# A change to a kernel

A Trainium2 kernel in raw Bass. Each change is traced through the code before it is run; then its result is given, and at the end why.

## The inputs

The reference program's inputs, by name, type and shape:

~~~text
x: float32 [2, 256, 64, 64]
L0_conv_gn_scale: float32 [256]
L0_conv_gn_bias: float32 [256]
L0_conv_w_qkv: float32 [768, 256]
L0_conv_b_qkv: float32 [768]
L0_conv_w_proj: float32 [256, 256]
L0_conv_b_proj: float32 [256]
L1_conv_bn1_g: float32 [256]
L1_conv_bn1_b: float32 [256]
L1_conv_qkv_dw: float32 [256, 1, 3, 3]
L1_conv_qkv_pw: float32 [768, 256]
L1_conv_rel_table: float32 [961, 8]
L1_conv_nq_g: float32 [8, 32]
L1_conv_nq_b: float32 [8, 32]
L1_conv_nk_g: float32 [8, 32]
L1_conv_nk_b: float32 [8, 32]
L1_conv_out_dw: float32 [256, 1, 3, 3]
L1_conv_out_pw: float32 [256, 256]
L1_conv_bn2_g: float32 [256]
L1_conv_bn2_b: float32 [256]
L1_conv_mlp_w: float32 [256, 256]
L2_conv_Wq: float32 [128, 256]
L2_conv_bq: float32 [128]
L2_conv_Wk: float32 [128, 256]
L2_conv_bk: float32 [128]
L2_conv_Wv: float32 [128, 256]
L2_conv_bv: float32 [128]
L2_conv_Wcat: float32 [1, 256]
L2_conv_Wexp: float32 [256, 128]
L2_conv_bexp: float32 [256]
L3_conv_gamma: float32 [256]
L3_conv_beta: float32 [256]
~~~

## The kernel

This version passes the check below. Parts that the changes do not touch are left out, as marked.

~~~python
from contextlib import ExitStack
import concourse.bass as bass
from concourse import mybir
F32 = mybir.dt.float32
BF16 = mybir.dt.bfloat16
U32 = mybir.dt.uint32
ALU = mybir.AluOpType
ACT = mybir.ActivationFunctionType
AX = mybir.AxisListType
ds = bass.ds
P = 128
B, C, IMG = 2, 256, 64
HW = IMG * IMG
KT = C // P
TB = 512
NTB = HW // TB
NH, DH = 4, 64
QKV = 3 * DH
V_COL = 2 * DH * NH
EPS_GN = 1e-5
GROUP0 = C // 32
SCALE0 = 1.0 / DH ** 0.5
NPAIR = HW // (2 * P)
POOL_PAIRS = 12
DVE_PAIRS = NPAIR - POOL_PAIRS
NBUF = 4
SUBS = TB // P
UNITS = SUBS * NTB
PER_SLOT = 3
# ... lines 30 to 36 left out
SLOTS = unit_slots()
LAST_UNIT_SLOT = max(j for j in range(NPAIR) if SLOTS[j])
assert SLOTS[LAST_UNIT_SLOT][-1] == UNITS - 1 and LAST_UNIT_SLOT + 2 < NPAIR
TURN_SLOT = LAST_UNIT_SLOT + 2
assert TURN_SLOT <= NPAIR - 2
SUM_SLOT = 2
PROJ_SLOTS = (5, 7)
assert max(PROJ_SLOTS) < TURN_SLOT
HEADS1, RS = 8, 16
D1 = C // HEADS1
NKEY = RS * RS
JT = NKEY // P
REP = IMG // RS
TABLE = 2 * RS - 1
ROWS = TB // IMG
PAD = IMG + 2
TAPS = [(dy, dx) for dy in range(3) for dx in range(3)]
PE_TAPS = 3
DVE_TAPS = len(TAPS) - PE_TAPS
EPS_BN = 1e-5
EPS_LN = 1e-6
RATIO = (IMG - 1) / (RS - 1)
PERIOD = 5
PERIOD_ROWS = int(PERIOD * RATIO)
GROUPS = RS // PERIOD
assert PERIOD_ROWS == PERIOD * RATIO and GROUPS * PERIOD + 1 == RS and GROUPS * PERIOD_ROWS + 1 == IMG
E2 = C // 2
NSEL = C // 32
EPS_L3 = 1e-5
BIAS_RUN = (RS - 1) * TABLE + RS + (P // RS) * TABLE
VEC_NAMES = {"gn_scale": KT, "gn_bias": KT, "b_qk": NH, "b_v": KT, "b_proj": KT,
             "bn1_g": KT, "bn1_b": KT, "dw1": KT * 9, "dw2": KT * 9, "nq_g": KT, "nq_b": KT, "bn2_g": KT,
             "bn2_b": KT, "bexp": KT, "bq": 1, "bk": 1, "bv": 1, "wq_c": 1, "wk_c": 1, "gamma": KT, "beta": KT}
VEC, NVEC = {}, 0
# ... lines 71 to 73 left out
ARENA_WORDS = 36200
# ... lines 75 to 77 left out
def build(nc, x, w_qkv_t, w_proj_t, vectors, w1_t, w_out_t, mlp_t, k_norm, rel_table, w2_qk, w2_v_t, w2_exp_t, out):
    ctx = ExitStack()
    with ctx:
        def sb(name, shape, dt=F32):
            return ctx.enter_context(nc.sbuf_tensor(name, shape, dt))
        def sem(name):
            return ctx.enter_context(nc.semaphore(name))
        X = sb("X", [P, B, KT, HW])
        vec = sb("vec", [P, NVEC])
        ident = sb("ident", [P, P])
        ones = sb("ones", [P, P])
# ... lines 89 to 91 left out
        def col(name, k=0, n=1):
            return vec[:, VEC[name] + k:VEC[name] + k + n]
        arena = sb("arena", [P, ARENA_WORDS])
        def carver(start, end):
            at = [start]
            def take(shape, dt=F32):
                n = 1
                for d in shape[1:]:
                    n *= d
                words = (n + 1) // 2 if dt == BF16 else n
                assert at[0] + words <= end, (at, words, end)
                tile = arena[0:shape[0], at[0]:at[0] + words]
                at[0] += words
                if dt != F32:
                    tile = tile.bitcast(dt)[:, 0:n]
                if len(shape) > 2:
                    names = " ".join("abcdef"[:len(shape) - 1])
                    tile = tile.rearrange(f"p ({names}) -> p {names}",
                                          **{c: d for c, d in zip("abcdef", shape[1:])})
                return tile
            return take
        early = carver(0, ARENA_WORDS)
        late = carver(0, ARENA_WORDS)
        Y = early([P, KT, HW])
        qk_hi = early([P, HW], BF16)
        qk_lo = early([P, HW], BF16)
        q_hh = early([P, HW], BF16)
        k_hl = early([P, HW], BF16)
        q_lm = early([DH + 2, HW], BF16)
        k_h1 = early([DH + 2, HW], BF16)
        v_sb = early([P, HW // P, DH])
        prob = early([P, NBUF, 2, TB])
        acc_pool = early([P, 2, TB])
        acc_dve = early([P, 2, TB])
        pool_total = early([P, TB])
        total = early([P, TB])
        inv_total = early([P, TB])
        o_raw = early([P, TB])
        o_norm = early([P, TB])
        wqkv = early([P, KT, NH * QKV])
        wproj = early([P, KT, C])
        wproj2 = early([P, NH, C])
        w_head = early([P, KT, QKV])
        wp_head = early([P, C])
        b_head = early([P, 1])
# ... lines 137 to 141 left out
        b_out = early([P, KT])
        part_max = early([P, SUBS, NTB])
        neg_max = early([P, SUBS])
        max_hi = early([SUBS, P], BF16)
        max_lo = early([SUBS, P], BF16)
        H = late([P, KT, PAD, PAD])
        Z = late([P, KT, HW])
        w1 = late([P, KT, 3 * C])
# ... lines 150 to 208 left out
        st = [ctx.enter_context(nc.psum_tensor(f"st{i}", [P, 2, TB], F32)) for i in range(2)]
        mx = [ctx.enter_context(nc.psum_tensor(f"mx{i}", [P, TB], F32)) for i in range(2)]
        pvo = ctx.enter_context(nc.psum_tensor("pvo", [P, TB], F32))
        misc = ctx.enter_context(nc.psum_tensor("misc", [P, TB], F32))
        bank = [st[0][:, 0, :], st[0][:, 1, :], st[1][:, 0, :], st[1][:, 1, :], mx[0][:, :], mx[1][:, :],
                pvo[:, :], misc[:, :]]
        consts_ready = sem("consts_ready")
        x_loaded = [sem(f"x_loaded{b}") for b in range(B)]
        weights_loaded = sem("weights_loaded")
        pool_chain = sem("pool_chain")
        dve_chain = sem("dve_chain")
# ... lines 220 to 231 left out
        qk_ready = sem("qk_ready")
        hi_done = sem("hi_done")
        lo_done = sem("lo_done")
        v_ready = sem("v_ready")
        v_copied = sem("v_copied")
        qk_placed = sem("qk_placed")
        mx_ready = sem("mx_ready")
        mx_free = sem("mx_free")
        neg_max_ready = sem("neg_max_ready")
        max_turned = sem("max_turned")
        max_hi_ready = sem("max_hi_ready")
        max_row_ready = sem("max_row_ready")
        max_placed = sem("max_placed")
        st_ready = sem("st_ready")
        exp_done = sem("exp_done")
        pv_done = sem("pv_done")
        pool_sums = sem("pool_sums")
        dve_sums = sem("dve_sums")
        pool_total_ready = sem("pool_total_ready")
        dve_folded = sem("dve_folded")
        total_ready = sem("total_ready")
        total_spread = sem("total_spread")
        inv_ready = sem("inv_ready")
        o_copied = sem("o_copied")
        o_norm_ready = sem("o_norm_ready")
        proj_ready = sem("proj_ready")
        y_added = sem("y_added")
# ... lines 259 to 322 left out
        def exps(g, j):
            return g * NPAIR + (j + 1)
        def pvs(g, j):
            return g * NPAIR + (j + 1 + NBUF)
        def pool_summed(g, j):
            return g * POOL_PAIRS + (POOL_PAIRS + j + 1)
        def dve_summed(g, j):
            return g * DVE_PAIRS + (DVE_PAIRS + j + 1)
        def convs(n, i):
            return (i + n * NTB) * KT
        def conv_steps(n, i):
            return (i + n * NTB) * (KT * (DVE_TAPS - 1))
# ... lines 335 to 338 left out
        def _(sp):
            sp.dma_start(vec[:, :], vectors).then_inc(weights_loaded, 16)
            for b in range(B):
                for k in range(KT):
                    sp.dma_start(X[:, b, k, :], x_t[b, :, k, :]).then_inc(x_loaded[b], 16)
                if b == 0:
                    sp.dma_start(wqkv[:, :, :], w_qkv_t.rearrange("(k p) o -> p k o", p=P)).then_inc(weights_loaded, 16)
                    sp.dma_start(wproj[:, :, :], w_proj_t.rearrange("(k p) o -> p k o", p=P)).then_inc(weights_loaded, 16)
                    for half in range(2):
                        sp.dma_start(wproj2[half * DH:(half + 1) * DH, :, :],
                                     w_proj_t.rearrange("(h d) o -> d h o", d=DH)).then_inc(weights_loaded, 16)
            def place_qk(hh):
                sp.wait_ge(hi_done, hh * NTB + NTB)
                sp.wait_ge(lo_done, hh * NTB + NTB)
                for dst, src in ((q_hh[0:DH, :], qk_hi[0:DH, :]), (q_hh[DH:P, :], qk_hi[0:DH, :]),
                                 (k_hl[0:DH, :], qk_hi[DH:P, :]), (k_hl[DH:P, :], qk_lo[DH:P, :]),
                                 (k_h1[0:DH, :], qk_hi[DH:P, :]), (q_lm[0:DH, :], qk_lo[0:DH, :])):
                    sp.dma_start(dst, src).then_inc(qk_placed, 16)
            def place_max(g, tb):
                sp.wait_ge(max_row_ready, g + 1)
                cols = ds(tb * TB, TB)
                sp.dma_start(q_lm[DH:DH + 1, cols], max_hi[:, :]).then_inc(max_placed, 16)
                sp.dma_start(q_lm[DH + 1:DH + 2, cols], max_lo[:, :]).then_inc(max_placed, 16)
            def load_weights():
                for dst, src in ((w1, w1_t), (w_out, w_out_t), (w_mlp, mlp_t), (w2v, w2_v_t)):
                    sp.dma_start(dst[:, :, :], src.rearrange("(k p) o -> p k o", p=P)).then_inc(weights1_loaded, 16)
                sp.dma_start(k_gb[:, :, :], k_norm).then_inc(weights1_loaded, 16)
                sp.dma_start(w2q[:, :, :], w2_qk).then_inc(weights1_loaded, 16)
                sp.dma_start(w2e[:, :], w2_exp_t).then_inc(weights1_loaded, 16)
            def load_table():
                for r in range(P // RS):
                    first = rel_table[:, r * TABLE:r * TABLE + BIAS_RUN]
                    src = bass.AP(first.tensor, first.offset, [[1, RS], [TABLE * TABLE, HEADS1], [1, BIAS_RUN]])
                    sp.dma_start(table[r * RS:(r + 1) * RS, :, 0:BIAS_RUN], src).then_inc(table_loaded, 16)
            def store_out():
                for b in range(B):
                    for k in range(KT):
                        sp.wait_ge(out_ready[k], b + 1)
                        sp.dma_start(out_t[b, :, k, :], X[:, b, k, :]).then_inc(stored, 16)
                sp.wait_ge(stored, 16 * B * KT)
            for b in range(B):
                with sp.Fori(0, NH) as h:
                    hh = h + b * NH
                    place_qk(hh)
                    with sp.Fori(0, NTB) as tb:
                        place_max(hh * NTB + tb, tb)
            sp.wait_ge(layer0_done, B)
            load_weights()
            load_table()
            store_out()
        @block.gpsimd
        def _(pool):
            pool.memset(eps[:, 0:1], EPS_BN).then_inc(consts_ready, 1)
            pool.memset(eps[:, 1:2], EPS_LN).then_inc(consts_ready, 1)
            pool.memset(ones[:, :], 1.0).then_inc(consts_ready, 1)
            pool.memset(ident[:, :], 0.0).then_inc(pool_chain, 1)
            pool.memset(mean8[:, :], 1.0 / GROUP0).then_inc(pool_chain, 1)
            pool.memset(mean32[:, :], 1.0 / 32).then_inc(pool_chain, 1)
            pool.wait_ge(pool_chain, 3)
            pool.affine_select(out=ident[:, :], in_=ident[:, :], compare_op=ALU.not_equal, fill=1.0,
                               base=0, pattern=[[-1, P]], channel_multiplier=1).then_inc(consts_ready, 1)
            chain = 3
            for m, n in ((mean8, GROUP0), (mean32, 32)):
                blocks = m[:, :].rearrange("p (a c) -> p a c", c=n)
                pool.affine_select(out=blocks, in_=blocks, compare_op=ALU.is_ge, fill=0.0, base=0,
                                   pattern=[[-n, P // n], [0, n]], channel_multiplier=1).then_inc(pool_chain, 1)
                chain += 1
                pool.wait_ge(pool_chain, chain)
                pool.affine_select(out=blocks, in_=blocks, compare_op=ALU.is_ge, fill=0.0, base=n - 1,
                                   pattern=[[n, P // n], [0, n]], channel_multiplier=-1).then_inc(consts_ready, 1)
            def later_constants():
                pool.wait_ge(consts_ready, 7)
                for n, name in enumerate(("dw1", "dw2")):
                    for k in range(KT):
                        for t in range(PE_TAPS):
                            pool.tensor_scalar(diag[:, n, k, t, :], ident[:, :], col(name, k * 9 + t), 0.0,
                                               ALU.mult, ALU.add).then_inc(diag_ready, 1)
                pool.iota(count[:, :], pattern=[[1, C]], base=0, channel_multiplier=0,
                          allow_small_or_imprecise_dtypes=True).then_inc(diag_ready, 1)
# ... lines 418 to 446 left out
        def _(act):
            def attention_layer():
                def prepare(hh):
                    act.wait_ge(head_w_ready, hh + 1)
                    for i in range(NTB):
                        act.wait_ge(qk_ready, hh * NTB + (i + 1))
                        act.activation(qk_hi[:, i * TB:(i + 1) * TB], st[i // 2 % 2][:, i % 2, :], ACT.Identity,
                                       bias=b_head[:, 0:1]).then_inc(hi_done, 1)
                        act.wait_ge(v_ready, hh * NTB + (i + 1))
                        act.activation(v_sb[:, SUBS * i:SUBS * (i + 1), :],
                                       mx[i % 2][:, 0:SUBS * DH].rearrange("p (s d) -> p s d", d=DH),
                                       ACT.Copy).then_inc(v_copied, 1)
                def copy_out(g):
                    act.wait_ge(pv_done, pvs(g, NPAIR - 1))
                    act.activation(o_raw[:, :], pvo[:, :], ACT.Copy).then_inc(o_copied, 1)
                def step(g, tail):
                    for j in range(NPAIR):
                        act.wait_ge(st_ready, exps(g, j))
                        act.wait_ge(pv_done, g * NPAIR + (j + 1))
                        if j >= NBUF:
                            act.wait_ge(pool_sums, pool_summed(g, j - NBUF))
                        else:
                            act.wait_ge(dve_sums, g * DVE_PAIRS + (j + 1))
                        act.activation(prob[:, j % NBUF, :, :], st[j % 2][:, :, :], ACT.Exp,
                                       scale=SCALE0).then_inc(exp_done, 1)
                        if j == 0 and tail:
                            copy_out(g + (-1))
                act.wait_ge(consts_ready, 7)
                act.sem_inc(o_copied, 1)
                for b in range(B):
                    act.wait_ge(group_var_ready, b + 1)
                    act.activation(gn[:, 3, :], misc[:, 4:4 + KT], ACT.Sqrt, bias=eps[:, 0:1]).then_inc(sd_ready, 1)
                    with act.Fori(0, NH) as h:
                        hh = h + b * NH
                        prepare(hh)
                        step(hh * NTB, tail=False)
                        with act.Fori(1, NTB) as tb:
                            step(hh * NTB + tb, tail=True)
                        copy_out(hh * NTB + (NTB - 1))
            def later_layers():
                def sqrt_of(dst, src, e):
                    return act.activation(dst, src, ACT.Sqrt, bias=eps[:, e:e + 1])
                def fill_h(b):
# ... lines 490 to 565 left out
        def _(dve):
            def attention_layer():
                chain = [0]
                def link(ins):
                    chain[0] += 1
                    ins.then_inc(dve_chain, 1)
                    dve.wait_ge(dve_chain, chain[0])
                dve.sem_inc(mx_free, 2)
                dve.sem_inc(dve_sums, DVE_PAIRS)
                dve.sem_inc(y_added, KT)
                dve.memset(k_h1[DH:DH + 2, :], 1.0).then_inc(consts_ready, 1)
                def group_norm(b):
                    dve.wait_ge(x_loaded[b], 16 * KT)
                    for k in range(KT):
# ... lines 580 to 608 left out
                def prepare(hh, h):
                    dve.tensor_copy(b_head[:, :], b_qk[:, ds(h, 1)])
                    for k in range(KT):
                        dve.tensor_scalar(w_head[:, k, 0:2 * DH], wqkv[:, k, ds(h * (2 * DH), 2 * DH)],
                                          gn[:, 5, k:k + 1], None, ALU.mult)
                        last = dve.tensor_scalar(w_head[:, k, 2 * DH:QKV], wqkv[:, k, ds(h * DH + V_COL, DH)],
                                                 gn[:, 5, k:k + 1], None, ALU.mult)
                    last.then_inc(head_w_ready, 1)
                    dve.wait_ge(head_w_ready, hh + 1)
                    for i in range(NTB):
                        cols = slice(i * TB, (i + 1) * TB)
                        dve.wait_ge(hi_done, hh * NTB + (i + 1))
                        dve.scalar_tensor_tensor(qk_lo[:, cols], st[i // 2 % 2][:, i % 2, :], b_head[:, 0:1],
                                                 qk_hi[:, cols], ALU.add, ALU.subtract).then_inc(lo_done, 1)
                def unit_max(g, u):
                    dve.wait_ge(mx_ready, g * UNITS + (u + 1))
                    dve.tensor_reduce(part_max[:, u // NTB, u % NTB:u % NTB + 1], mx[u % 2][:, :], AX.X,
                                      ALU.max).then_inc(mx_free, 1)
                def row_max(g):
                    dve.wait_ge(mx_free, g * UNITS + (UNITS + 2))
                    dve.tensor_reduce(neg_max[:, :], part_max[:, :, :], AX.X, ALU.max, negate=True)\
                        .then_inc(neg_max_ready, 1)
                def max_row(g):
                    dve.wait_ge(max_turned, g + 1)
                    dve.tensor_copy(max_hi[:, :], misc[0:SUBS, 0:P]).then_inc(max_hi_ready, 1)
                    dve.wait_ge(max_hi_ready, g + 1)
                    dve.tensor_tensor(max_lo[:, :], misc[0:SUBS, 0:P], max_hi[:, :], ALU.subtract)\
                        .then_inc(max_row_ready, 1)
                def pair_sum(g, i):
                    j = POOL_PAIRS + i
                    dve.wait_ge(exp_done, exps(g, j))
                    if i == 0:
                        dve.tensor_copy(acc_dve[:, :, :], prob[:, j % NBUF, :, :]).then_inc(dve_sums, 1)
                    else:
                        dve.wait_ge(dve_sums, dve_summed(g, i - 1))
                        dve.tensor_tensor(acc_dve[:, :, :], acc_dve[:, :, :], prob[:, j % NBUF, :, :],
                                          ALU.add).then_inc(dve_sums, 1)
                def all_sums(g):
                    pair_sum(g, DVE_PAIRS - 1)
                    dve.wait_ge(dve_sums, dve_summed(g, DVE_PAIRS - 1))
                    dve.tensor_tensor(total[:, :], acc_dve[:, 0, :], acc_dve[:, 1, :], ALU.add).then_inc(dve_folded, 1)
                    dve.wait_ge(dve_folded, g + 1)
                    dve.wait_ge(pool_total_ready, g + 2)
                    dve.tensor_tensor(total[:, :], total[:, :], pool_total[:, :], ALU.add).then_inc(total_ready, 1)
                def normalise(g):
                    dve.wait_ge(total_spread, g + 1)
                    dve.reciprocal(inv_total[:, :], misc[:, :]).then_inc(inv_ready, 1)
                    dve.wait_ge(inv_ready, g + 1)
                    dve.wait_ge(o_copied, g + 2)
                    dve.tensor_tensor(o_norm[:, :], o_raw[:, :], inv_total[:, :], ALU.mult).then_inc(o_norm_ready, 1)
                def add_out(g, tb, m):
                    dve.wait_ge(proj_ready, g * KT + (m + 1))
                    y = Y[:, m, ds(tb * TB, TB)]
                    dve.tensor_tensor(y, misc[:, :], y, ALU.add).then_inc(y_added, 1)
                def step(g, tb, tail, turn):
                    if tail:
                        all_sums(g + (-1))
                    for j in range(NPAIR):
                        if turn:
                            for u in SLOTS[j]:
                                unit_max(g + 1, u)
                        if tail and j == SUM_SLOT:
                            normalise(g + (-1))
                        if tail and j in PROJ_SLOTS:
                            add_out(g + (-1), tb + (-1), PROJ_SLOTS.index(j))
                        if turn and j == LAST_UNIT_SLOT:
                            row_max(g + 1)
                        if turn and j == TURN_SLOT:
                            max_row(g + 1)
                        if j > POOL_PAIRS:
                            pair_sum(g, j - 1 - POOL_PAIRS)
                def tail_alone(g, tb):
                    all_sums(g)
                    normalise(g)
                    for m in range(KT):
                        add_out(g, tb, m)
                for b in range(B):
# ... lines 686 to 688 left out
                    with dve.Fori(0, NH) as h:
                        hh = h + b * NH
                        prepare(hh, h)
                        for u in range(UNITS):
                            unit_max(hh * NTB, u)
                        row_max(hh * NTB)
                        max_row(hh * NTB)
                        step(hh * NTB, 0, tail=False, turn=True)
                        with dve.Fori(1, NTB - 1) as tb:
                            step(hh * NTB + tb, tb, tail=True, turn=True)
# ... lines 699 to 811 left out
                    def per_head(a):
                        return a.rearrange("p (h d) -> p h d", d=D1)
                    def spread(a):
                        return a.unsqueeze(2).broadcast_to([P, HEADS1, D1])
# ... lines 816 to 1018 left out
        @block.tensor
        def _(pe):
            def attention_layer():
                pe.wait_ge(consts_ready, 7)
                pe.wait_ge(weights_loaded, 16 * 5)
                pe.sem_inc(pv_done, NBUF)
                def group_norm(b):
                    pe.wait_ge(ch_mean_ready, b + 1)
                    pe.matmul(misc[:, 0:KT], mean8[:, :], gn[:, 0, :], start=True, stop=True).then_inc(group_mean_ready, 1)
                    pe.wait_ge(ch_spread_ready, b + 1)
                    pe.matmul(misc[:, 4:4 + KT], mean8[:, :], gn[:, 4, :], start=True, stop=True).then_inc(group_var_ready, 1)
                    pe.wait_ge(affine_ready, b + 1)
                    for h in range(NH):
                        for k in range(KT):
                            pe.matmul(misc[:, 8 + h:9 + h], wqkv[:, k, h * 2 * DH:(h + 1) * 2 * DH], gn[:, 6, k:k + 1],
                                      start=(k == 0), stop=(k == KT - 1))
                    for m in range(KT):
                        for k in range(KT):
                            last = pe.matmul(misc[:, 16 + m:17 + m], wqkv[:, k, V_COL + m * P:V_COL + (m + 1) * P],
                                             gn[:, 6, k:k + 1], start=(k == 0), stop=(k == KT - 1))
                    last.then_inc(bias_ready, 1)
                    pe.wait_ge(bv_ready, b + 1)
                    for m in range(KT):
                        for k in range(KT):
                            last = pe.matmul(misc[:, 24 + m:25 + m], wproj[:, k, m * P:(m + 1) * P], b_v[:, k:k + 1],
                                             start=(k == 0), stop=(k == KT - 1))
                    last.then_inc(out_bias_ready, 1)
                def prepare(b, hh):
                    pe.wait_ge(head_w_ready, hh + 1)
                    for i in range(NTB):
                        if i >= 4:
                            pe.wait_ge(lo_done, hh * NTB + (i - 3))
                        for k in range(KT):
                            last = pe.matmul(st[i // 2 % 2][:, i % 2, :], w_head[:, k, 0:2 * DH],
                                             X[:, b, k, i * TB:(i + 1) * TB], start=(k == 0), stop=(k == KT - 1))
                        last.then_inc(qk_ready, 1)
                        if i >= 2:
                            pe.wait_ge(v_copied, hh * NTB + (i - 1))
                        for s in range(SUBS):
                            tok = (i * SUBS + s) * P
                            for k in range(KT):
                                last = pe.matmul(mx[i % 2][:, s * DH:(s + 1) * DH], X[:, b, k, tok:tok + P],
                                                 w_head[:, k, 2 * DH:QKV], start=(k == 0), stop=(k == KT - 1))
                        last.then_inc(v_ready, 1)
                    pe.wait_ge(v_copied, hh * NTB + NTB)
                    pe.wait_ge(lo_done, hh * NTB + NTB)
                    pe.wait_ge(qk_placed, hh * (16 * 6) + 16 * 6)
                def unit(g, tb, u):
                    pe.wait_ge(mx_free, g * UNITS + (u + 1))
                    keys = slice(u % NTB * TB, (u % NTB + 1) * TB)
                    pe.matmul(mx[u % 2][:, :], q_hh[:, ds(tb * TB + u // NTB * P, P)], k_hl[:, keys],
                              start=True, stop=True).then_inc(mx_ready, 1)
                def turn_max(g):
                    pe.wait_ge(neg_max_ready, g + 1)
                    pe.transpose(misc[0:SUBS, 0:P], neg_max[:, :], ident[:, :]).then_inc(max_turned, 1)
                def scores(g, tb, j):
                    cols = ds(tb * TB, TB)
                    for c in range(2):
                        keys = slice((2 * j + c) * P, (2 * j + c + 1) * P)
                        pe.matmul(st[j % 2][:, c, :], k_hl[:, keys], q_hh[:, cols], start=True, stop=False)
                        last = pe.matmul(st[j % 2][:, c, :], k_h1[:, keys], q_lm[:, cols], start=False, stop=True)
                    last.then_inc(st_ready, 1)
                def weighted_values(g, j):
                    pe.wait_ge(exp_done, exps(g, j))
                    for c in range(2):
                        last = pe.matmul(pvo[c * DH:(c + 1) * DH, :], v_sb[:, 2 * j + c, :], prob[:, j % NBUF, c, :],
                                         start=(j == 0), stop=(j == NPAIR - 1))
                    last.then_inc(pv_done, 1)
                def spread_total(g):
                    pe.wait_ge(total_ready, g + 1)
                    pe.matmul(misc[:, :], ones[:, :], total[:, :], start=True, stop=True).then_inc(total_spread, 1)
                def project(g, m):
                    pe.wait_ge(o_norm_ready, g + 1)
                    if m:
                        pe.wait_ge(y_added, g * KT + (m + KT))
                    pe.matmul(misc[:, :], wp_head[:, m * P:(m + 1) * P], o_norm[:, :],
                              start=True, stop=True).then_inc(proj_ready, 1)
                def step(g, tb, tail, turn):
                    pe.wait_ge(max_placed, g * 32 + 32)
                    for j in range(NPAIR):
                        scores(g, tb, j)
                        if turn:
                            for u in SLOTS[j]:
                                unit(g + 1, tb + 1, u)
                        if j == 0 and tail:
                            weighted_values(g + (-1), NPAIR - 1)
                        if j == 1:
                            pe.wait_ge(o_copied, g + 1)
                        if j >= 1:
                            weighted_values(g, j - 1)
                        if tail and j == SUM_SLOT:
                            spread_total(g + (-1))
                        if tail and j in PROJ_SLOTS:
                            project(g + (-1), PROJ_SLOTS.index(j))
                        if turn and j == TURN_SLOT:
                            if tail:
                                pe.wait_ge(y_added, g * KT + KT)
                            turn_max(g + 1)
                def tail_alone(g):
                    weighted_values(g, NPAIR - 1)
                    spread_total(g)
                    for m in range(KT):
                        project(g, m)
                    pe.wait_ge(y_added, g * KT + 2 * KT)
                for b in range(B):
                    group_norm(b)
                    with pe.Fori(0, NH) as h:
                        hh = h + b * NH
                        prepare(b, hh)
                        for u in range(UNITS):
                            unit(hh * NTB, 0, u)
                        turn_max(hh * NTB)
                        pe.wait_ge(max_row_ready, hh * NTB + 1)
                        pe.wait_ge(head_wp_ready, hh + 1)
                        step(hh * NTB, 0, tail=False, turn=True)
                        with pe.Fori(1, NTB - 1) as tb:
# ... lines 1135 to 1313 left out
def kernel(**inputs):
# ... lines 1315 to 1318 left out
    def columns(v):
        return _np.asarray(v).reshape(-1, P).T
    def taps(w):
        return _np.asarray(w).reshape(KT, P, 9).transpose(1, 0, 2).reshape(P, KT * 9)
# ... lines 1323 to 1354 left out
    args = [nc.dram_tensor(f"in_{n}", a.shape, _mybir.dt.from_np(a.dtype), kind="ExternalInput").ap()
            for n, a in arrays.items()]
    result = nc.dram_tensor("out_0", (B, C, IMG, IMG), F32, kind="ExternalOutput").ap()
# ... lines 1358 to 1361 left out
~~~

## The check

Each version is built for the chip and then run in the instruction-level simulator with its race detector on. The run must end, and the outputs must be finite and agree with the reference within bounds. A version can fail by a data race, a semaphore race, a deadlock, NaN or inf, wrong values, a read of memory that it has not written, or a refusal by the build. The simulator fills memory that was never written with NaN and refuses most reads of bytes that still belong to an earlier tile.

## Change 1, to the kernel above

~~~diff
--- before.py
+++ after.py
@@ -39,8 +39,11 @@
 assert SLOTS[LAST_UNIT_SLOT][-1] == UNITS - 1 and LAST_UNIT_SLOT + 2 < NPAIR
 TURN_SLOT = LAST_UNIT_SLOT + 2
 assert TURN_SLOT <= NPAIR - 2
-SUM_SLOT = 2
+SUM_SLOT, INV_SLOT = 2, 3
 PROJ_SLOTS = (5, 7)
+LO_ROW = 32
+PARTS = 4
+CONSTS = 6
 assert max(PROJ_SLOTS) < TURN_SLOT
 HEADS1, RS = 8, 16
 D1 = C // HEADS1
@@ -113,19 +116,17 @@
         early = carver(0, ARENA_WORDS)
         late = carver(0, ARENA_WORDS)
         Y = early([P, KT, HW])
-        qk_hi = early([P, HW], BF16)
-        qk_lo = early([P, HW], BF16)
         q_hh = early([P, HW], BF16)
         k_hl = early([P, HW], BF16)
-        q_lm = early([DH + 2, HW], BF16)
-        k_h1 = early([DH + 2, HW], BF16)
+        q_lm = early([P, HW], BF16)
+        k_h1 = early([P, HW], BF16)
         v_sb = early([P, HW // P, DH])
         prob = early([P, NBUF, 2, TB])
         acc_pool = early([P, 2, TB])
         acc_dve = early([P, 2, TB])
         pool_total = early([P, TB])
         total = early([P, TB])
-        inv_total = early([P, TB])
+        inv_cols = early([P, SUBS])
         o_raw = early([P, TB])
         o_norm = early([P, TB])
         wqkv = early([P, KT, NH * QKV])
@@ -142,8 +143,8 @@
         b_out = early([P, KT])
         part_max = early([P, SUBS, NTB])
         neg_max = early([P, SUBS])
-        max_hi = early([SUBS, P], BF16)
-        max_lo = early([SUBS, P], BF16)
+        max_cols = early([P, SUBS, LO_ROW + 1], BF16)
+        ident_bf = early([P, P], BF16)
         H = late([P, KT, PAD, PAD])
         Z = late([P, KT, HW])
         w1 = late([P, KT, 3 * C])
@@ -213,6 +214,7 @@
         bank = [st[0][:, 0, :], st[0][:, 1, :], st[1][:, 0, :], st[1][:, 1, :], mx[0][:, :], mx[1][:, :],
                 pvo[:, :], misc[:, :]]
         consts_ready = sem("consts_ready")
+        ident_ready = sem("ident_ready")
         x_loaded = [sem(f"x_loaded{b}") for b in range(B)]
         weights_loaded = sem("weights_loaded")
         pool_chain = sem("pool_chain")
@@ -234,14 +236,13 @@
         lo_done = sem("lo_done")
         v_ready = sem("v_ready")
         v_copied = sem("v_copied")
-        qk_placed = sem("qk_placed")
         mx_ready = sem("mx_ready")
         mx_free = sem("mx_free")
         neg_max_ready = sem("neg_max_ready")
         max_turned = sem("max_turned")
         max_hi_ready = sem("max_hi_ready")
+        max_cols_ready = sem("max_cols_ready")
         max_row_ready = sem("max_row_ready")
-        max_placed = sem("max_placed")
         st_ready = sem("st_ready")
         exp_done = sem("exp_done")
         pv_done = sem("pv_done")
@@ -250,8 +251,9 @@
         pool_total_ready = sem("pool_total_ready")
         dve_folded = sem("dve_folded")
         total_ready = sem("total_ready")
-        total_spread = sem("total_spread")
+        total_turned = sem("total_turned")
         inv_ready = sem("inv_ready")
+        inv_spread = sem("inv_spread")
         o_copied = sem("o_copied")
         o_norm_ready = sem("o_norm_ready")
         proj_ready = sem("proj_ready")
@@ -347,18 +349,6 @@
                     for half in range(2):
                         sp.dma_start(wproj2[half * DH:(half + 1) * DH, :, :],
                                      w_proj_t.rearrange("(h d) o -> d h o", d=DH)).then_inc(weights_loaded, 16)
-            def place_qk(hh):
-                sp.wait_ge(hi_done, hh * NTB + NTB)
-                sp.wait_ge(lo_done, hh * NTB + NTB)
-                for dst, src in ((q_hh[0:DH, :], qk_hi[0:DH, :]), (q_hh[DH:P, :], qk_hi[0:DH, :]),
-                                 (k_hl[0:DH, :], qk_hi[DH:P, :]), (k_hl[DH:P, :], qk_lo[DH:P, :]),
-                                 (k_h1[0:DH, :], qk_hi[DH:P, :]), (q_lm[0:DH, :], qk_lo[0:DH, :])):
-                    sp.dma_start(dst, src).then_inc(qk_placed, 16)
-            def place_max(g, tb):
-                sp.wait_ge(max_row_ready, g + 1)
-                cols = ds(tb * TB, TB)
-                sp.dma_start(q_lm[DH:DH + 1, cols], max_hi[:, :]).then_inc(max_placed, 16)
-                sp.dma_start(q_lm[DH + 1:DH + 2, cols], max_lo[:, :]).then_inc(max_placed, 16)
             def load_weights():
                 for dst, src in ((w1, w1_t), (w_out, w_out_t), (w_mlp, mlp_t), (w2v, w2_v_t)):
                     sp.dma_start(dst[:, :, :], src.rearrange("(k p) o -> p k o", p=P)).then_inc(weights1_loaded, 16)
@@ -376,12 +366,6 @@
                         sp.wait_ge(out_ready[k], b + 1)
                         sp.dma_start(out_t[b, :, k, :], X[:, b, k, :]).then_inc(stored, 16)
                 sp.wait_ge(stored, 16 * B * KT)
-            for b in range(B):
-                with sp.Fori(0, NH) as h:
-                    hh = h + b * NH
-                    place_qk(hh)
-                    with sp.Fori(0, NTB) as tb:
-                        place_max(hh * NTB + tb, tb)
             sp.wait_ge(layer0_done, B)
             load_weights()
             load_table()
@@ -396,7 +380,7 @@
             pool.memset(mean32[:, :], 1.0 / 32).then_inc(pool_chain, 1)
             pool.wait_ge(pool_chain, 3)
             pool.affine_select(out=ident[:, :], in_=ident[:, :], compare_op=ALU.not_equal, fill=1.0,
-                               base=0, pattern=[[-1, P]], channel_multiplier=1).then_inc(consts_ready, 1)
+                               base=0, pattern=[[-1, P]], channel_multiplier=1).then_inc(ident_ready, 1)
             chain = 3
             for m, n in ((mean8, GROUP0), (mean32, 32)):
                 blocks = m[:, :].rearrange("p (a c) -> p a c", c=n)
@@ -407,7 +391,7 @@
                 pool.affine_select(out=blocks, in_=blocks, compare_op=ALU.is_ge, fill=0.0, base=n - 1,
                                    pattern=[[n, P // n], [0, n]], channel_multiplier=-1).then_inc(consts_ready, 1)
             def later_constants():
-                pool.wait_ge(consts_ready, 7)
+                pool.wait_ge(consts_ready, CONSTS)
                 for n, name in enumerate(("dw1", "dw2")):
                     for k in range(KT):
                         for t in range(PE_TAPS):
@@ -448,18 +432,25 @@
             def attention_layer():
                 def prepare(hh):
                     act.wait_ge(head_w_ready, hh + 1)
+                    q, k = slice(0, DH), slice(DH, P)
                     for i in range(NTB):
+                        cols = slice(i * TB, (i + 1) * TB)
                         act.wait_ge(qk_ready, hh * NTB + (i + 1))
-                        act.activation(qk_hi[:, i * TB:(i + 1) * TB], st[i // 2 % 2][:, i % 2, :], ACT.Identity,
-                                       bias=b_head[:, 0:1]).then_inc(hi_done, 1)
+                        for dst, half in ((q_hh[q, cols], q), (k_hl[k, cols], k), (q_hh[k, cols], q), (k_h1[k, cols], k)):
+                            act.activation(dst, st[i // 2 % 2][half, i % 2, :], ACT.Identity,
+                                           bias=b_head[half, 0:1]).then_inc(hi_done, 1)
                         act.wait_ge(v_ready, hh * NTB + (i + 1))
                         act.activation(v_sb[:, SUBS * i:SUBS * (i + 1), :],
-                                       mx[i % 2][:, 0:SUBS * DH].rearrange("p (s d) -> p s d", d=DH),
+                                       pvo[:, 0:SUBS * DH].rearrange("p (s d) -> p s d", d=DH),
                                        ACT.Copy).then_inc(v_copied, 1)
+                def max_row(g, tb):
+                    act.wait_ge(max_turned, g + 1)
+                    act.activation(q_lm[0:LO_ROW + 1, ds(tb * TB, TB)], misc[0:LO_ROW + 1, :], ACT.Copy)\
+                        .then_inc(max_row_ready, 1)
                 def copy_out(g):
                     act.wait_ge(pv_done, pvs(g, NPAIR - 1))
                     act.activation(o_raw[:, :], pvo[:, :], ACT.Copy).then_inc(o_copied, 1)
-                def step(g, tail):
+                def step(g, tb, tail, turn):
                     for j in range(NPAIR):
                         act.wait_ge(st_ready, exps(g, j))
                         act.wait_ge(pv_done, g * NPAIR + (j + 1))
@@ -471,7 +462,9 @@
                                        scale=SCALE0).then_inc(exp_done, 1)
                         if j == 0 and tail:
                             copy_out(g + (-1))
-                act.wait_ge(consts_ready, 7)
+                        if turn and j == TURN_SLOT:
+                            max_row(g + 1, tb + 1)
+                act.wait_ge(consts_ready, CONSTS)
                 act.sem_inc(o_copied, 1)
                 for b in range(B):
                     act.wait_ge(group_var_ready, b + 1)
@@ -479,9 +472,11 @@
                     with act.Fori(0, NH) as h:
                         hh = h + b * NH
                         prepare(hh)
-                        step(hh * NTB, tail=False)
-                        with act.Fori(1, NTB) as tb:
-                            step(hh * NTB + tb, tail=True)
+                        max_row(hh * NTB, 0)
+                        step(hh * NTB, 0, tail=False, turn=True)
+                        with act.Fori(1, NTB - 1) as tb:
+                            step(hh * NTB + tb, tb, tail=True, turn=True)
+                        step(hh * NTB + (NTB - 1), NTB - 1, tail=True, turn=False)
                         copy_out(hh * NTB + (NTB - 1))
             def later_layers():
                 def sqrt_of(dst, src, e):
@@ -573,7 +568,13 @@
                 dve.sem_inc(mx_free, 2)
                 dve.sem_inc(dve_sums, DVE_PAIRS)
                 dve.sem_inc(y_added, KT)
-                dve.memset(k_h1[DH:DH + 2, :], 1.0).then_inc(consts_ready, 1)
+                dve.memset(q_lm[0:DH, :], 0.0)
+                dve.memset(max_cols[:, :, :], 0.0)
+                link(dve.memset(k_h1[0:DH, :], 0.0))
+                dve.memset(k_h1[0:1, :], 1.0)
+                link(dve.memset(k_h1[LO_ROW:LO_ROW + 1, :], 1.0))
+                dve.wait_ge(ident_ready, 1)
+                dve.tensor_copy(ident_bf[:, :], ident[:, :]).then_inc(consts_ready, 1)
                 def group_norm(b):
                     dve.wait_ge(x_loaded[b], 16 * KT)
                     for k in range(KT):
@@ -615,25 +616,32 @@
                                                  gn[:, 5, k:k + 1], None, ALU.mult)
                     last.then_inc(head_w_ready, 1)
                     dve.wait_ge(head_w_ready, hh + 1)
-                    for i in range(NTB):
-                        cols = slice(i * TB, (i + 1) * TB)
-                        dve.wait_ge(hi_done, hh * NTB + (i + 1))
-                        dve.scalar_tensor_tensor(qk_lo[:, cols], st[i // 2 % 2][:, i % 2, :], b_head[:, 0:1],
-                                                 qk_hi[:, cols], ALU.add, ALU.subtract).then_inc(lo_done, 1)
+                    q, k = slice(0, DH), slice(DH, P)
+                    for i in range(NTB + 1):
+                        if i < NTB:
+                            cols = slice(i * TB, (i + 1) * TB)
+                            his = (hh * NTB + i) * PARTS
+                            for n, (dst, half, hi) in enumerate(((q_lm[k, cols], q, q_hh[q, cols]),
+                                                                 (k_hl[q, cols], k, k_hl[k, cols]))):
+                                dve.wait_ge(hi_done, his + PARTS)
+                                dve.scalar_tensor_tensor(dst, st[i // 2 % 2][half, i % 2, :], b_head[half, 0:1], hi,
+                                                         ALU.add, ALU.subtract).then_inc(lo_done, 1)
+                        if i > 0:
+                            for u in range((i - 1) * SUBS, i * SUBS):
+                                unit_max(hh * NTB, u)
                 def unit_max(g, u):
                     dve.wait_ge(mx_ready, g * UNITS + (u + 1))
-                    dve.tensor_reduce(part_max[:, u // NTB, u % NTB:u % NTB + 1], mx[u % 2][:, :], AX.X,
+                    dve.tensor_reduce(part_max[:, u % SUBS, u // SUBS:u // SUBS + 1], mx[u % 2][:, :], AX.X,
                                       ALU.max).then_inc(mx_free, 1)
                 def row_max(g):
                     dve.wait_ge(mx_free, g * UNITS + (UNITS + 2))
                     dve.tensor_reduce(neg_max[:, :], part_max[:, :, :], AX.X, ALU.max, negate=True)\
                         .then_inc(neg_max_ready, 1)
-                def max_row(g):
-                    dve.wait_ge(max_turned, g + 1)
-                    dve.tensor_copy(max_hi[:, :], misc[0:SUBS, 0:P]).then_inc(max_hi_ready, 1)
+                    dve.wait_ge(neg_max_ready, g + 1)
+                    dve.tensor_copy(max_cols[:, :, 0], neg_max[:, :]).then_inc(max_hi_ready, 1)
                     dve.wait_ge(max_hi_ready, g + 1)
-                    dve.tensor_tensor(max_lo[:, :], misc[0:SUBS, 0:P], max_hi[:, :], ALU.subtract)\
-                        .then_inc(max_row_ready, 1)
+                    dve.tensor_tensor(max_cols[:, :, LO_ROW], neg_max[:, :], max_cols[:, :, 0], ALU.subtract)\
+                        .then_inc(max_cols_ready, 1)
                 def pair_sum(g, i):
                     j = POOL_PAIRS + i
                     dve.wait_ge(exp_done, exps(g, j))
@@ -650,12 +658,13 @@
                     dve.wait_ge(dve_folded, g + 1)
                     dve.wait_ge(pool_total_ready, g + 2)
                     dve.tensor_tensor(total[:, :], total[:, :], pool_total[:, :], ALU.add).then_inc(total_ready, 1)
+                def invert(g):
+                    dve.wait_ge(total_turned, g + 1)
+                    dve.reciprocal(inv_cols[:, :], misc[:, 0:SUBS]).then_inc(inv_ready, 1)
                 def normalise(g):
-                    dve.wait_ge(total_spread, g + 1)
-                    dve.reciprocal(inv_total[:, :], misc[:, :]).then_inc(inv_ready, 1)
-                    dve.wait_ge(inv_ready, g + 1)
                     dve.wait_ge(o_copied, g + 2)
-                    dve.tensor_tensor(o_norm[:, :], o_raw[:, :], inv_total[:, :], ALU.mult).then_inc(o_norm_ready, 1)
+                    dve.wait_ge(inv_spread, g + 1)
+                    dve.tensor_tensor(o_norm[:, :], o_raw[:, :], misc[:, :], ALU.mult).then_inc(o_norm_ready, 1)
                 def add_out(g, tb, m):
                     dve.wait_ge(proj_ready, g * KT + (m + 1))
                     y = Y[:, m, ds(tb * TB, TB)]
@@ -668,17 +677,18 @@
                             for u in SLOTS[j]:
                                 unit_max(g + 1, u)
                         if tail and j == SUM_SLOT:
+                            invert(g + (-1))
+                        if tail and j == INV_SLOT:
                             normalise(g + (-1))
                         if tail and j in PROJ_SLOTS:
                             add_out(g + (-1), tb + (-1), PROJ_SLOTS.index(j))
                         if turn and j == LAST_UNIT_SLOT:
                             row_max(g + 1)
-                        if turn and j == TURN_SLOT:
-                            max_row(g + 1)
                         if j > POOL_PAIRS:
                             pair_sum(g, j - 1 - POOL_PAIRS)
                 def tail_alone(g, tb):
                     all_sums(g)
+                    invert(g)
                     normalise(g)
                     for m in range(KT):
                         add_out(g, tb, m)
@@ -689,10 +699,7 @@
                     with dve.Fori(0, NH) as h:
                         hh = h + b * NH
                         prepare(hh, h)
-                        for u in range(UNITS):
-                            unit_max(hh * NTB, u)
                         row_max(hh * NTB)
-                        max_row(hh * NTB)
                         step(hh * NTB, 0, tail=False, turn=True)
                         with dve.Fori(1, NTB - 1) as tb:
                             step(hh * NTB + tb, tb, tail=True, turn=True)
@@ -1019,7 +1026,7 @@
         @block.tensor
         def _(pe):
             def attention_layer():
-                pe.wait_ge(consts_ready, 7)
+                pe.wait_ge(consts_ready, CONSTS)
                 pe.wait_ge(weights_loaded, 16 * 5)
                 pe.sem_inc(pv_done, NBUF)
                 def group_norm(b):
@@ -1045,32 +1052,40 @@
                     last.then_inc(out_bias_ready, 1)
                 def prepare(b, hh):
                     pe.wait_ge(head_w_ready, hh + 1)
-                    for i in range(NTB):
-                        if i >= 4:
-                            pe.wait_ge(lo_done, hh * NTB + (i - 3))
-                        for k in range(KT):
-                            last = pe.matmul(st[i // 2 % 2][:, i % 2, :], w_head[:, k, 0:2 * DH],
-                                             X[:, b, k, i * TB:(i + 1) * TB], start=(k == 0), stop=(k == KT - 1))
-                        last.then_inc(qk_ready, 1)
-                        if i >= 2:
-                            pe.wait_ge(v_copied, hh * NTB + (i - 1))
-                        for s in range(SUBS):
-                            tok = (i * SUBS + s) * P
+                    pe.wait_ge(o_copied, hh * NTB + 1)
+                    for i in range(NTB + 1):
+                        if i < NTB:
+                            if i >= 4:
+                                pe.wait_ge(lo_done, (hh * NTB + (i - 3)) * 2)
                             for k in range(KT):
-                                last = pe.matmul(mx[i % 2][:, s * DH:(s + 1) * DH], X[:, b, k, tok:tok + P],
-                                                 w_head[:, k, 2 * DH:QKV], start=(k == 0), stop=(k == KT - 1))
-                        last.then_inc(v_ready, 1)
+                                last = pe.matmul(st[i // 2 % 2][:, i % 2, :], w_head[:, k, 0:2 * DH],
+                                                 X[:, b, k, i * TB:(i + 1) * TB], start=(k == 0), stop=(k == KT - 1))
+                            last.then_inc(qk_ready, 1)
+                            if i > 0:
+                                pe.wait_ge(v_copied, hh * NTB + i)
+                            for s in range(SUBS):
+                                tok = (i * SUBS + s) * P
+                                for k in range(KT):
+                                    last = pe.matmul(pvo[:, s * DH:(s + 1) * DH], X[:, b, k, tok:tok + P],
+                                                     w_head[:, k, 2 * DH:QKV], start=(k == 0), stop=(k == KT - 1))
+                            last.then_inc(v_ready, 1)
+                        if i > 0:
+                            pe.wait_ge(hi_done, (hh * NTB + i) * PARTS)
+                            pe.wait_ge(lo_done, (hh * NTB + i) * 2)
+                            for u in range((i - 1) * SUBS, i * SUBS):
+                                unit(hh * NTB, 0, u)
                     pe.wait_ge(v_copied, hh * NTB + NTB)
-                    pe.wait_ge(lo_done, hh * NTB + NTB)
-                    pe.wait_ge(qk_placed, hh * (16 * 6) + 16 * 6)
                 def unit(g, tb, u):
                     pe.wait_ge(mx_free, g * UNITS + (u + 1))
-                    keys = slice(u % NTB * TB, (u % NTB + 1) * TB)
-                    pe.matmul(mx[u % 2][:, :], q_hh[:, ds(tb * TB + u // NTB * P, P)], k_hl[:, keys],
+                    keys = slice(u // SUBS * TB, (u // SUBS + 1) * TB)
+                    pe.matmul(mx[u % 2][:, :], q_hh[:, ds(tb * TB + u % SUBS * P, P)], k_hl[:, keys],
                               start=True, stop=True).then_inc(mx_ready, 1)
                 def turn_max(g):
-                    pe.wait_ge(neg_max_ready, g + 1)
-                    pe.transpose(misc[0:SUBS, 0:P], neg_max[:, :], ident[:, :]).then_inc(max_turned, 1)
+                    pe.wait_ge(max_cols_ready, g + 1)
+                    for s in range(SUBS):
+                        last = pe.matmul(misc[0:LO_ROW + 1, s * P:(s + 1) * P], max_cols[:, s, :], ident_bf[:, :],
+                                         start=True, stop=True)
+                    last.then_inc(max_turned, 1)
                 def scores(g, tb, j):
                     cols = ds(tb * TB, TB)
                     for c in range(2):
@@ -1084,9 +1099,17 @@
                         last = pe.matmul(pvo[c * DH:(c + 1) * DH, :], v_sb[:, 2 * j + c, :], prob[:, j % NBUF, c, :],
                                          start=(j == 0), stop=(j == NPAIR - 1))
                     last.then_inc(pv_done, 1)
-                def spread_total(g):
+                def turn_total(g):
                     pe.wait_ge(total_ready, g + 1)
-                    pe.matmul(misc[:, :], ones[:, :], total[:, :], start=True, stop=True).then_inc(total_spread, 1)
+                    for s in range(SUBS):
+                        last = pe.matmul(misc[:, s:s + 1], total[:, s * P:(s + 1) * P], ones[:, 0:1], start=True, stop=True)
+                    last.then_inc(total_turned, 1)
+                def spread_inverse(g):
+                    pe.wait_ge(inv_ready, g + 1)
+                    for s in range(SUBS):
+                        last = pe.matmul(misc[:, s * P:(s + 1) * P], inv_cols[:, s:s + 1].broadcast_to([P, P]), ident[:, :],
+                                         start=True, stop=True)
+                    last.then_inc(inv_spread, 1)
                 def project(g, m):
                     pe.wait_ge(o_norm_ready, g + 1)
                     if m:
@@ -1094,20 +1117,26 @@
                     pe.matmul(misc[:, :], wp_head[:, m * P:(m + 1) * P], o_norm[:, :],
                               start=True, stop=True).then_inc(proj_ready, 1)
                 def step(g, tb, tail, turn):
-                    pe.wait_ge(max_placed, g * 32 + 32)
+                    pe.wait_ge(max_row_ready, g + 1)
                     for j in range(NPAIR):
+                        units = SLOTS[j] if turn else []
+                        for u in units[0:1]:
+                            unit(g + 1, tb + 1, u)
                         scores(g, tb, j)
-                        if turn:
-                            for u in SLOTS[j]:
-                                unit(g + 1, tb + 1, u)
+                        for u in units[1:2]:
+                            unit(g + 1, tb + 1, u)
                         if j == 0 and tail:
                             weighted_values(g + (-1), NPAIR - 1)
                         if j == 1:
                             pe.wait_ge(o_copied, g + 1)
                         if j >= 1:
                             weighted_values(g, j - 1)
+                        for u in units[2:]:
+                            unit(g + 1, tb + 1, u)
                         if tail and j == SUM_SLOT:
-                            spread_total(g + (-1))
+                            turn_total(g + (-1))
+                        if tail and j == INV_SLOT:
+                            spread_inverse(g + (-1))
                         if tail and j in PROJ_SLOTS:
                             project(g + (-1), PROJ_SLOTS.index(j))
                         if turn and j == TURN_SLOT:
@@ -1116,7 +1145,8 @@
                             turn_max(g + 1)
                 def tail_alone(g):
                     weighted_values(g, NPAIR - 1)
-                    spread_total(g)
+                    turn_total(g)
+                    spread_inverse(g)
                     for m in range(KT):
                         project(g, m)
                     pe.wait_ge(y_added, g * KT + 2 * KT)
@@ -1125,10 +1155,7 @@
                     with pe.Fori(0, NH) as h:
                         hh = h + b * NH
                         prepare(b, hh)
-                        for u in range(UNITS):
-                            unit(hh * NTB, 0, u)
                         turn_max(hh * NTB)
-                        pe.wait_ge(max_row_ready, hh * NTB + 1)
                         pe.wait_ge(head_wp_ready, hh + 1)
                         step(hh * NTB, 0, tail=False, turn=True)
                         with pe.Fori(1, NTB - 1) as tb:
~~~

### Trace

1. Hunks in order.
- Constants: `INV_SLOT` 3, `LO_ROW` 32, `PARTS` 4, `CONSTS` 6.
- Arena: `qk_hi`, `qk_lo`, `inv_total`, `max_hi` and `max_lo` go; `q_lm` and `k_h1` become [P, HW]; `inv_cols`, `max_cols` and `ident_bf` arrive.
- Semaphores: `qk_placed`, `max_placed` and `total_spread` go; `ident_ready`, `max_cols_ready`, `total_turned` and `inv_spread` arrive.
- SP: `place_qk`, `place_max` and their loop go.
- Pool: `ident` signals `ident_ready`; the wait becomes `CONSTS`.
- ACT: four Identity writes per block, V read from `pvo`, new `max_row`, loop split by `turn`.
- DVE: memsets, two-part lo, interleaved `unit_max`, new `row_max`, `invert`, `normalise`.
- PE: interleaved units, V into `pvo`, `turn_max` by matmul, `turn_total`, `spread_inverse`, units spread inside a slot.

2. Space. Removed words per partition: 2048+2048+508+128. Added: 66+64. `q_lm` and `k_h1` already took 2048 words each. The early carve shrinks. Its offsets move under `late`; the SP loads wait `layer0_done`, while the other late writers are not judged.

3. Does `consts_ready` reach 6? Pool gives eps twice, `ones`, and the second select of `mean8` and of `mean32`: 5. DVE gives one at `ident_bf`. Total 6, so each printed wait needs every increment. `ident` is covered because DVE waits `ident_ready` 1 first, so `later_constants` and PE's use of `ident` follow. Waits in left-out lines cannot be counted here.

4. DVE setup. `k_h1[0:DH]` is zeroed under `link`, which waits; then row 0 and row 32 are set to 1. `q_lm[0:DH]` and `max_cols` are zeroed without their own increment, but the `ident_bf` copy is later on the same queue, which the Trainium skill calls strict FIFO for VectorE; the passing `b_head` copy is published the same way by `head_w_ready`. `link` counts through `chain[0]`, so later printed waits shift with it.

5. Do the operands carry the right parts? ACT writes `q_hh` both halves = q hi, `k_hl[64:]` and `k_h1[64:]` = k hi. DVE writes `q_lm[64:]` = q lo and `k_hl[0:64]` = k lo. Scores give k_lo·q_hi + k_hi·q_hi + k_hi·q_lo + rows 0 and 32 of `q_lm`. Rows 1..31 arrive as zeros through `max_cols`, rows 33..63 stay from the memset. All 128 rows are written before reading.

6. Legality of half-partition operands. Starts are 0 or 64; input and bias share `half`, and only the output moves to the other half. In `scalar_tensor_tensor` there is one PSUM tensor input, and the SBUF tensor `hi` starts in the same quadrant as the pointer scalar. So neither the two-PSUM rule nor the quadrant hang applies.

7. `hi_done`, head 0. Block 0 raises 1..4; DVE waits `his + PARTS` = 4 before touching the same st bank, so ACT and DVE do not share it. Block 7 needs 32. PE rewrites a bank at i=4 after `lo_done` (4-3)*2 = 2, both parts of block 0. Head 1 starts at hi 36, lo 18. A single engine increments each.

8. Can the interleaved prepare deadlock? PE i=1: qk block 1, V block 1 after `v_copied` 1, then hi 4, lo 2, units 0..3. DVE i=1: lo of block 1, then `unit_max` 0..3. The lo needs qk 1, already issued by PE. Unit 2 needs `mx_free` 3 from `unit_max` 0, which needs only unit 0. PE i=4 needs lo of block 0, done at DVE i=0. At i=8 only units 28..31 remain. No cycle closes.

9. Removed waits: `lo_done` at the end of prepare is replaced by (8)*2 at i=8; `qk_placed` by hi 32 and lo 16; `max_placed` by `max_row_ready` g+1. ACT's overwrite of the previous head's `q_hh` follows `qk_ready`, which PE raises behind all earlier PE reads.

10. V in `pvo`. PE waits `o_copied` hh*8+1: seed 1 plus hh*8 copies, exactly the last copy of the previous head. Each later block waits `v_copied` i. The four column groups open one after another, so each start clears only bits of finished groups. `weighted_values(g, 0)` follows `v_copied` hh*8+8. `mx` no longer holds V, and the unit numbering in `mx_free` runs on through g.

11. Unit indices. PE takes query block u%4 and key block u//4; DVE stores at `part_max[:, u % SUBS, u // SUBS]`. u=0 → (0,0), u=17 → (1,4), u=31 → (3,7). Every cell is filled.

12. Max path. `row_max` waits `neg_max_ready`, then `max_hi_ready`, before each same-engine read. PE waits `max_cols_ready`. Is `max_cols` overwritten too soon? `row_max(g+2)` follows unit results of g+2, which PE issues after `turn_max(g+1)` has been queued in order; matmuls complete in order. The four matmuls give [33,128] each, filling columns 0..511, and ACT reads exactly [0:33, 0:512].

13. Who else uses `misc` then? With tail, PE waits `y_added` g*2+2: seed 2 plus both adds of every g' up to g-1. Without tail, `tail_alone` of the previous head waited g*2+4. After it, the next step waits `max_row_ready` before any further `misc` write. ACT's `q_lm` write goes to columns tb+1 while PE reads tb: disjoint.

14. ACT now stops at `TURN_SLOT`. It has already issued exp(TURN), so PE's `weighted_values(g, TURN-1)` can finish. PE then needs adds from slots 5 and 7 and `row_max` at the earlier `LAST_UNIT_SLOT`; TURN ≤ 14 gives last unit slot ≤ 12, before any in-loop `pair_sum`. The values of `SLOTS` are left out, but the asserts bound them enough. ACT tb runs 0, 1..6, 7, with `turn` false at 7, matching PE's `turn=True` trips, and DVE's `row_max` g+1.

15. Normalisation. `turn_total`: out[m, s] = sum over k of `total[k, s*P+m]`, columns 0..3 all written, read by `reciprocal(inv_cols, misc[:, 0:SUBS])`. `spread_inverse`: out[m, n] = sum_k inv[k,s]·I[k,n] = inv[n,s] in every row, the wanted broadcast. Both operands are fp32 as before; the stationary step of 0 is a plain step along the partition, and the Trainium skill names no limit that forbids it for an fp32 stationary operand.

16. Ordering of 15. PE overwrites `misc` after `inv_ready`; DVE reads after `inv_spread`; `project` waits `o_norm_ready`. `invert(g)` rewrites `inv_cols` after `normalise(g-1)` waited `inv_spread` g. In `normalise` only `misc` is PSUM. DVE at slot 2 waits PE's slot-2 `turn_total`, which needs `total_ready` issued at step start; PE slot 3 waits `inv_ready` from slot 2. No loop.

17. Moved units. Units 0 and 1 of a step find `mx` free from the previous g (2 + (g+1)*32). Unit 2 needs `unit_max` 0, after `all_sums(g-1)`, which needs exp(g-1,15), not held by any PE instruction still behind unit 2. In the tail this is later than before relative to `weighted_values(g-1, 15)`, so looser.

18. Weighing. No fault found. The riskiest new access is the sharing of `misc` between ACT's `max_row` and PE, closed by `pe.wait_ge(max_row_ready, g + 1)`; next is the zero-step stationary operand. Left-out lines (`unit_slots`, late carving) carry the remaining doubt. The forecast is a pass.

Verdict before the run: it passes the check (chance of passing: 82 in 100).

### Result

The version passed the check.

## Why change 1 passed

A near version failed with a data race:

~~~text
PsumBankConflict: PSUM bank conflict (core 0): DVE READ(st0) and the earlier Activation READ(st0) both use PSUM bank 0, partitions 0-31, and nothing orders them: the earlier instruction is Activation instruction #4 and engine DVE is only synchronized with Activation instructions through #2.
Prior Instruction I-381 : ACT Activation out=[dt.bfloat16@arena_set+4649984:[[72400, 64], [1, 512]]] in=[dt.float32@st0_set:[[1024, 64], [1, 512]], dt.float32@arena_set+30340:[[36200, 64], [1, 1]], 1, 0] func=ActivationFunctionType.Identity  update:S[hi_done]++1
[cut]
~~~

From that version to this one:

~~~diff
--- before.py
+++ after.py
@@ -624,5 +624,5 @@
                             for n, (dst, half, hi) in enumerate(((q_lm[k, cols], q, q_hh[q, cols]),
                                                                  (k_hl[q, cols], k, k_hl[k, cols]))):
-                                dve.wait_ge(hi_done, his + (n + 1))
+                                dve.wait_ge(hi_done, his + PARTS)
                                 dve.scalar_tensor_tensor(dst, st[i // 2 % 2][half, i % 2, :], b_head[half, 0:1], hi,
                                                          ALU.add, ALU.subtract).then_inc(lo_done, 1)
~~~

It could most easily have broken at the score banks in `prepare`. For each block, ACT now reads one bank four times, twice per half: q into `q_hh[q, cols]`, k into `k_hl[k, cols]`, q into `q_hh[k, cols]` and k into `k_h1[k, cols]`. DVE then reads the same bank twice. The passing version holds both DVE reads behind `dve.wait_ge(hi_done, his + PARTS)`, that is 4 for block 0 of head 0, so all four ACT reads are complete.

The near version waited `his + (n + 1)`. For n = 0 that is 1, which covers the first write of `hi`, the data dependence, but not ACT's third read of the same partitions. The message fits. Its prior Activation reads 64 partitions of `st0` from its start. Its output lies 64 rows of 72400 plus 16384 elements into the arena, which is `q_hh[k, cols]`, the third of the four. DVE was ordered only through Activation #2, and this one is #4.

The deciding rule comes from the message and the Trainium skill's PSUM page alike: two engines on one bank and quadrant need ordering, even when both only read. That page measured ScalarE-read with VectorE-read as raising an error on trn2. This near version is not run on a chip.

The trace in hindsight. Step 7 decided it: "DVE waits `his + PARTS` = 4 before touching the same st bank". Its counts hold: 32 for block 7, 36 and 18 for the first block of head 1, and `lo_done` 2 at i=4. The closing step called the sharing of `misc` the riskiest access, while the near run broke in the st banks that step 7 had closed. Step 14 took PE's `turn` trips partly from left-out lines, and steps 14 and 17 leaned on the unseen `SLOTS`. For the check, the pass settles those and the zero-step stationary operand; it settles nothing about the chip.

To carry over. When one engine's single read of a PSUM bank is split into several and another engine reads that bank too, check that the second engine's wait counts every one of those reads that shares a quadrant with its own, not only the one that writes the operand it needs.
